# A change to a kernel

A Trainium2 kernel in raw Bass. Each change is traced through the code before it is run; then its result is given, and at the end why.

## The inputs

From the reference program:

~~~python
kernel_name = 'mk_conv_seq_d4_conv_nchw64_578b1a'
~~~

The reference program's inputs, by name, type and shape:

~~~text
x: float32 [4, 64, 64, 64]
L0_conv_dwh_w: float32 [64, 1, 3, 1]
L0_conv_dwh_b: float32 [64]
L0_conv_dww_w: float32 [64, 1, 1, 3]
L0_conv_dww_b: float32 [64]
L0_conv_conv_w: float32 [64, 64, 1, 1]
L0_conv_conv_b: float32 [64]
L0_conv_bn_g: float32 [64]
L0_conv_bn_b: float32 [64]
L0_conv_bn_m: float32 [64]
L0_conv_bn_v: float32 [64]
L0_conv_ln_g: float32 [64]
L0_conv_ln_b: float32 [64]
L0_conv_in_proj_w: float32 [256, 64]
L0_conv_convd_w: float32 [128, 1, 4]
L0_conv_convd_b: float32 [128]
L0_conv_x_proj_w: float32 [36, 128]
L0_conv_dt_proj_w: float32 [128, 4]
L0_conv_dt_proj_b: float32 [128]
L0_conv_A_log: float32 [128, 16]
L0_conv_Dp: float32 [128]
L0_conv_out_proj_w: float32 [64, 128]
L1_conv_hd_w: float32 [96, 64]
L1_conv_hm_in_w: float32 [384, 96]
L1_conv_hm_conv_w: float32 [192, 1, 4]
L1_conv_hm_conv_b: float32 [192]
L1_conv_hm_xproj_w: float32 [198, 192]
L1_conv_hm_dproj_w: float32 [192, 6]
L1_conv_hm_dproj_b: float32 [192]
L1_conv_hm_A_log: float32 [192, 96]
L1_conv_hm_D: float32 [192]
L1_conv_hm_out_w: float32 [96, 192]
L1_conv_hu_w: float32 [64, 96]
L1_conv_hn_gamma: float32 [64]
L1_conv_hn_beta: float32 [64]
L1_conv_hn_mean: float32 [64]
L1_conv_hn_var: float32 [64]
L1_conv_wd_w: float32 [96, 64]
L1_conv_wm_in_w: float32 [384, 96]
L1_conv_wm_conv_w: float32 [192, 1, 4]
L1_conv_wm_conv_b: float32 [192]
L1_conv_wm_xproj_w: float32 [198, 192]
L1_conv_wm_dproj_w: float32 [192, 6]
L1_conv_wm_dproj_b: float32 [192]
L1_conv_wm_A_log: float32 [192, 96]
L1_conv_wm_D: float32 [192]
L1_conv_wm_out_w: float32 [96, 192]
L1_conv_wu_w: float32 [64, 96]
L1_conv_wn_gamma: float32 [64]
L1_conv_wn_beta: float32 [64]
L1_conv_wn_mean: float32 [64]
L1_conv_wn_var: float32 [64]
L2_conv_w1: float32 [32, 64, 3, 3]
L2_conv_b1: float32 [32]
L2_conv_w2: float32 [9, 32, 1, 1]
L2_conv_b2: float32 [9]
L3_conv_in_proj_w: float32 [256, 64]
L3_conv_conv_w: float32 [128, 4]
L3_conv_conv_b: float32 [128]
L3_conv_x_proj_w: float32 [36, 128]
L3_conv_dt_proj_w: float32 [128, 4]
L3_conv_dt_proj_b: float32 [128]
L3_conv_A_log: float32 [128, 16]
L3_conv_D: float32 [128]
L3_conv_out_proj_w: float32 [64, 128]
L3_conv_proj_w: float32 [64, 64]
L3_conv_proj_b: float32 [64]
L3_conv_ln_g: float32 [64]
L3_conv_ln_b: float32 [64]
~~~

## The kernel

This version passes the check below. Parts that the changes do not touch are left out, as marked.

~~~python
from contextlib import ExitStack
import numpy as np
import concourse.bass as bass
from concourse import mybir
F32 = mybir.dt.float32
BF16 = mybir.dt.bfloat16
ALU = mybir.AluOpType
ACT = mybir.ActivationFunctionType
AX_X = mybir.AxisListType.X
B, C, H, W = 4, 64, 64, 64
L = H * W
NT = B * L
TOK = 512
# ... lines 14 to 16 left out
HT = TILES // 2
HIST = 3
# ... lines 19 to 21 left out
D = 128
NS = 16
RANK = 4
DX = 192
NX = 96
RX = 6
EX = 96
JB = DX // 64
SEQ = 64
NSEQ = TOK // SEQ
TB = 2 * SEQ
# ... lines 33 to 38 left out
def phase_conv_norm(nc, sem, ident_in, w, x, seq_s, hn_s):
    with ExitStack() as ctx:
        def sb(name, shape):
            return ctx.enter_context(nc.sbuf_tensor("a_" + name, shape, F32))
# ... lines 43 to 85 left out
        with nc.Block() as block:
# ... lines 87 to 120 left out
            def _(dve):
# ... lines 122 to 145 left out
                for g in range(2):
# ... lines 147 to 149 left out
                    for n in range(5):
                        last = v.tensor_scalar(tapw[q, n, q], convT[q, :], taps[q, n:n + 1], None, ALU.mult)
# ... lines 152 to 228 left out
def phase_mamba(nc, sem, ident_in, tag, w, u_s, res_s, out_s, reset, final):
    with ExitStack() as ctx:
        def sb(name, shape, dtype=F32):
            return ctx.enter_context(nc.sbuf_tensor(tag + name, shape, dtype))
# ... lines 233 to 262 left out
        half = sb("half", [C, 3])
# ... lines 264 to 268 left out
        xc = sb("xc", [D, 2, TOK])
# ... lines 270 to 289 left out
        py = ps("py", [128, 2, TOK])
        BANKS = 3
        AT = dict(conv=4, gates=6, rest=6, low=8, gated=5, out=15, silu_out=3, tanhs=3, high=5,
                  softplus=10, middle=8, log=12, squares=1, rsqrt=4, tanh_out=5, norm=4, steps=10,
                  out_final=10, in_proj0=0, in_proj1=1, gate_proj=2, x_proj=4, dt_proj=8,
                  out_proj=12, variance=12)
# ... lines 296 to 307 left out
        s_ready, s_done, s_out = sem(tag + "ready"), sem(tag + "tile_done"), sem(tag + "stored")
        s_xz, s_tanh, s_v, s_xc, s_gate = (sem(tag + n) for n in ("in_proj", "tanh", "conv", "xc", "gate"))
# ... lines 310 to 325 left out
        with nc.Block() as block:
# ... lines 327 to 368 left out
            def _(dve):
# ... lines 370 to 421 left out
                def gated(T, tp):
                    dve.wait_ge(s_y, (T + 1) * NS + GV)
                    v.tensor_tensor(yz[:], py[:, tp], gate[:, tp], ALU.mult).then_inc(s_yz, 1)
# ... lines 425 to 432 left out
                def product(i, p, r, n):
                    un, bank = i * NS + n, (r + n) % BANKS
                    dve.wait_ge(s_bb, un + 1)
                    v.tensor_tensor(pb[:, bank, :], pb[:, bank, :], dx[:, p], ALU.mult).then_inc(s_b, 1)
# ... lines 437 to 574 left out
            def _(pool):
                tt = nc.gpsimd.tensor_tensor
                pool.wait_ge(s_ready, 1)
                def steps(T, tp):
                    pool.wait_ge(s_sp, T + 1)
                    tt(dt[:, tp], dt[:, tp], sp[:], ALU.add).then_inc(s_dt, 1)
                    pool.wait_ge(s_dt, T + 1)
                    pool.wait_ge(s_xc, T + 1)
                    tt(dx[:, tp], dt[:, tp], xc[:, tp], ALU.mult).then_inc(s_dx, 1)
                def norm(T):
# ... lines 585 to 587 left out
                    tt(n3[:], n1[:], n2[:], ALU.mult).then_inc(s_pn, 1)
                def out_final(T, tp):
# ... lines 590 to 592 left out
                    tt(ot[:], n3[:], res[:, tp], ALU.add).then_inc(s_done, 1)
                steps(0, 0)
                for i, p, r, before, behind in tiles(pool):
                    for n in range(NS):
# ... lines 597 to 600 left out
                        tt(gv[:, n % GV, :], hs[:, n, :], cv[:, n % CV, :], ALU.mult).then_inc(s_g, 1)
# ... lines 602 to 611 left out
            def _(pe):
# ... lines 613 to 622 left out
                def in_proj(T, tp, m, first):
                    if m == 0:
                        pe.wait_ge(s_u[tp], T * 16 + (32 if tp == 0 else 16))
                        if not first:
                            pe.wait_ge(s_rest, T)
                    t.matmul(pf[:], tapw[:, m, :], u[:, tp, 2 * m:2 * m + TOK], start=(m == 0), stop=(m == 1))
                def gate_proj(T, tp, first):
                    if not first:
                        pe.wait_ge(s_act, 2 * T)
                    t.matmul(pg[:], gatew[:], u[0:C, tp, HIST:SLOT], start=True, stop=True).then_inc(s_xz, 1)
                def x_proj(T, tp):
                    pe.wait_ge(s_xc, T + 1)
                    t.matmul(pf[:], wbc[:].rearrange("p a n -> p (a n)"), xc[:, tp], start=True, stop=True).then_inc(s_rows, 1)
                def dt_proj(T, tp):
                    pe.wait_ge(s_gate, T + 1)
                    t.matmul(pg[:], wdt[:], xc[:, tp], start=True, stop=True).then_inc(s_dtp, 1)
                def out_proj(T, tp):
                    pe.wait_ge(s_yz, T + 1)
                    t.matmul(py[0:C, tp], outT[:], yz[:], start=True, stop=True).then_inc(s_o, 1)
# ... lines 642 to 701 left out
def phase_axis(nc, sem, ident_in, tag, w, x_s, pd_s, acc_s, vertical):
    with ExitStack() as ctx:
        def sb(name, shape, dtype=F32):
            return ctx.enter_context(nc.sbuf_tensor(tag + name, shape, dtype))
# ... lines 706 to 708 left out
        tri = sb("tri", [128, TB])
        mask = sb("mask", [128, JB * TB])
        ones = sb("ones", [JB, JB, TB])
# ... lines 712 to 726 left out
        low4 = sb("low4", [128, 16])
        mark = sb("mark", [1, 8])
        xt = sb("xt", [128, 2 * NSEQ * (HIST + SEQ)])
# ... lines 730 to 736 stand in the diff
        dt = rl
        dx = sb("dx", [128, JB, TB])
        dxs = sb("dxs", [128, 2, DX])
        sf = sb("sf", [128, JB * TB])
        sfx = ab
        rest = sf
        pieces = sb("pieces", [128, 3, JB * TB], BF16)
        bct = sb("bct", [128, 2, 2 * 2 * NX])
        lt = sb("lt", [128, 2, 2 * JQ, TB], BF16)
# ... lines 746 to 749 left out
        sm = sb("sm", [128, 2, 4, DX])
        held = sb("held", [128, 2, 8, DX])
        sent = sb("sent", [128, 2, 8, DX])
        tb = sb("tb", [128, 6, 2, TB])
        yb = sb("yb", [128, JB, 2, 64])
        yz = th[:].rearrange("p (j t) -> p j t", j=JB)
        if vertical:
# ... lines 757 to 768 left out
        s_ff, s_fe = sem(tag + "front_full"), sem(tag + "front_free")
        s_th, s_tz, s_act, s_ln, s_dt, s_sf, s_sfx = (sem(tag + n) for n in ("sig_x", "sig_z", "act_step", "log", "dt",
                                                                            "prefix", "suffix"))
        s_p1, s_rest, s_p2, s_pc = (sem(tag + n) for n in ("piece1", "piece_rest", "piece2", "piece3"))
        s_dx, s_dxt, s_e, s_c, s_r = (sem(tag + n) for n in ("dx", "dx_turned", "exponents", "c_made", "ratio_made"))
        s_x, s_z, s_wd, s_add, s_tr = (sem(tag + n) for n in ("products", "sums", "weighted", "added", "tree"))
        s_r0, s_res = sem(tag + "residual_step"), sem(tag + "residual")
# ... lines 776 to 778 left out
        s_da = sem(tag + "block_accumulated")
        s_img, s_st = sem(tag + "image_loaded"), sem(tag + "image_stored")
        PAIRS, GRP, UN = 96, 36, 24
        NT2 = NT // (2 * TB)
        BODY = 6
# ... lines 784 to 814 stand in the diff
        def ahead(what, g, n):
            return max([i + 1 for i, x in enumerate(SUMS[:SUMS.index((what, g, n))]) if x[1] == g] + [0])
        def own(P):
            return sum(1 for k in range(P) if k not in OTHER)
# ... lines 819 to 831 stand in the diff
        inT = raw[0:EX, 128:128 + 2 * DX]
        outw2 = raw[0:EX, 512:512 + 2 * DX].rearrange("e (j g d) -> e j g d", j=JB, g=2)
        upT = raw[0:EX, 1024:1024 + C]
# ... lines 835 to 843 left out
        if vertical:
# ... lines 845 to 847 left out
        with nc.Block() as block:
            @block.sync
            def _(sp):
                def ld(dst, src):
                    sp.dma_start(dst, src).then_inc(s_w, 16)
# ... lines 853 to 865 left out
                def load_x(at, half):
                    b2, row = at
                    for g in range(2):
                        q = slice(64 * g, 64 * g + 64)
                        src = x_s[:, g * HT * TOK:(g + 1) * HT * TOK].rearrange("c (b h w) -> c b h w", b=2, w=W)
                        if vertical:
                            src = src[:, bass.ds(b2, 1), :, bass.ds(row, NSEQ)].squeeze(1)
                            dst = xt3[q, HIST:HIST + SEQ, half * NSEQ:(half + 1) * NSEQ]
                        else:
                            src = src[:, bass.ds(b2, 1), bass.ds(row, NSEQ), :].squeeze(1)
                            dst = xt3[q, half * NSEQ:(half + 1) * NSEQ, HIST:HIST + SEQ]
                        sp.dma_start(dst, src).then_inc(s_xt, 16)
# ... lines 878 to 880 left out
                def val(x):
                    return x if isinstance(x, int) else sp.snap(x)
                def store_columns(G, made):
                    sp.wait_ge(s_fe, made)
                    ring = G % 2 * 8 if isinstance(G, int) else sp.snap((G & 1) * 8)
                    cols4 = acc_s.rearrange("p (b h w) -> p b h w", b=2, w=W)
                    sp.dma_start(cols4[:, bass.ds(val(upper(G, 3)), 1), :, bass.ds(val((G & 7) * 8), 8)].squeeze(1),
                                 stage[:, :, bass.ds(ring, 8)]).then_inc(s_st, 16)
                def load_image(T, p):
                    if not (isinstance(T, int) and T < 2):
                        sp.wait_ge(s_st, val(T * 16 - 16))
                    sp.dma_start(image[:, p, :], acc_s[:, bass.ds(val(T * TB), TB)]).then_inc(s_img, 16)
                def store_image(T, p):
                    sp.wait_ge(s_res, val(T + 2))
                    sp.dma_start(acc_s[:, bass.ds(val(T * TB), TB)], image[:, p, :]).then_inc(s_st, 16)
                def feed(m, k):
                    F = m * 8 + k
                    made, stored, used = val(F + 1), val(F * 96 + 96), val(F * GRP + GRP)
# ... lines 899 to 907 left out
                    sp.wait_ge(s_e, used)
                    for i in range(8):
                        sp.dma_start(lt[16 * i:16 * i + 16, k % 2],
# ... lines 911 to 919 stand in the diff
                        if not (isinstance(F, int) and F < 1):
                            load_image(F - 1, 1 - k % 2)
                for k in range(8):
                    feed(0, k)
                with sp.Fori(0, NT2 // 8 - 1) as m:
# ... lines 925 to 931 stand in the diff
                    load_image(NT2 - 1, 1)
                    store_image(NT2 - 1, 1)
                    sp.wait_ge(s_st, 16 * NT2)
                sp.wait_ge(s_xt, 32 * (NT2 // 4 + 1))
            @block.vector
            def _(dve):
# ... lines 938 to 951 left out
                v.tensor_copy(ones[:], ident[0:JB, 0:JB].unsqueeze(2).broadcast_to([JB, JB, TB]))
                step(v.tensor_tensor_scan(tri[:], mask[:, 0:TB], ident[:], 0.0, ALU.mult, ALU.add))
# ... lines 954 to 964 left out
                for g in range(2):
# ... lines 966 to 969 left out
                    last = v.tensor_copy(inz[q, :, q], pe_e[q, 0, DX:2 * DX].rearrange("p (j d) -> p j d", j=JB))
# ... lines 971 to 1003 left out
                def make_xc(F, q):
                    dve.wait_ge(s_th, F + 1)
                    v.tensor_tensor(xc[:, q].rearrange("p j t -> p (j t)"), pf[:, 0:JB * TB], th[:],
                                    ALU.mult).then_inc(s_fe, 1)
# ... lines 1008 to 1010 left out
                def make_gate(F, q):
                    dve.wait_ge(s_tz, F + 1)
                    v.tensor_tensor(gate[:, q], pf[:, 0:JB * TB], th[:], ALU.mult).then_inc(s_fe, 1)
                def gated(f, q):
                    dve.wait_ge(s_ff, f + 1)
                    v.tensor_tensor(th[:], pf[:, 0:JB * TB], gate[:, q],
                                    ALU.mult).then_inc(s_fe, 1)
                def product(T, par, P, bc_done):
# ... lines 1019 to 1033 left out
                    for m in range(2):
                        ins = v.scalar_tensor_tensor(
                            xr[:, P % 3, m * DX:(m + 1) * DX], cbuf[:, ch % 2, (n + m) % 16, :],
                            bct[:, par, g * 2 * NX + n + m:g * 2 * NX + n + m + 1], pdx[:, g * DX:(g + 1) * DX],
                            ALU.mult, ALU.mult)
                    ins.then_inc(s_x, 1)
                def dx_copy(F):
                    if not (isinstance(F, int) and F == 0):
                        dve.wait_ge(s_xo, F * len(OTHER))
                    v.tensor_copy(dxs[:].rearrange("p g d -> p (g d)"), pdx[:, 0:2 * DX]).then_inc(s_dxs, 1)
                def place(g, u, at):
# ... lines 1045 to 1051 stand in the diff
                        n = RINGED.index((g, u)) if u != KEPT[g][0] else None
                        if n is not None and n >= 3:
                            dve.wait_ge(s_add, T * NA + NA + summed("add", *RINGED[n - 3]))
                        elif not first and n is not None:
                            before = max(m for m in range(len(RINGED)) if m % 3 == n % 3)
                            dve.wait_ge(s_add, T * NA + summed("add", *RINGED[before]))
                        elif not first:
# ... lines 1059 to 1072 stand in the diff
                    if P % 8 == 0:
                        dve.wait_ge(s_r, T * GRP + 3 * ch + 5)
                    if P % 2 == 0:
                        room(T, g, u)
                    dve.wait_ge(s_z, T * PAIRS + P + 1)
                    for m in range(2):
                        ins = v.scalar_tensor_tensor(
                            place(g, u, (P % 2) * 2 + m), pz[:, P % 2, m * DX:(m + 1) * DX],
                            bct[:, par, g * 2 * NX + NX + n + m:g * 2 * NX + NX + n + m + 1],
# ... lines 1082 to 1084 left out
                make_xc(0, 0)
# ... lines 1086 to 1091 left out
                for d in range(9, 11):
                    last = make_decay(d)
                last.then_inc(s_dec, 1)
# ... lines 1095 to 1121 stand in the diff
                def ld(dst, src):
                    act.dma_start(dst, src).then_inc(s_w, 16)
                ld(inT, w["inT"])
# ... lines 1125 to 1141 left out
                def columns(F, gates):
                    act.wait_ge(s_xt, (F >> 2) * 32 + 32)
                    if gates is not None:
                        act.wait_ge(s_ff, gates)
                    a.activation(xs[:], xt3[:, :, bass.ds((F & 7) * 2, 2)].rearrange("p h s -> p s h"),
                                 ACT.Copy).then_inc(s_xs, 1)
                def sig_x(f):
                    act.wait_ge(s_ff, f + 1)
                    a.activation(th[:], pf[:, 0:JB * TB], ACT.Sigmoid).then_inc(s_th, 1)
                def sig_z(f):
                    act.wait_ge(s_ff, f + 1)
                    a.activation(th[:], pf[:, 0:JB * TB], ACT.Sigmoid).then_inc(s_tz, 1)
                def parts(f):
                    act.wait_ge(s_ff, f + 1)
                    a.activation(ab[:], pf[:, 0:JB * TB], ACT.Abs).then_inc(s_act, 1)
                    a.activation(rl[:], pf[:, 0:JB * TB], ACT.Relu).then_inc(s_fe, 1)
# ... lines 1158 to 1162 left out
                def bc_copy(f, q):
                    act.wait_ge(s_ff, f + 1)
                    a.activation(bct[:, q], pf[:, 0:4 * NX], ACT.Copy).then_inc(s_fe, 1)
                def piece1(F):
                    act.wait_ge(s_sfx, F + 1)
                    if not (isinstance(F, int) and F == 0):
                        act.wait_ge(s_pd, F * 96)
                    a.activation(pieces[:, 0], sfx[:], ACT.Copy).then_inc(s_p1, 1)
# ... lines 1171 to 1173 left out
                def out(T, f):
                    act.wait_ge(s_ff, f + 1)
                    if vertical:
                        act.wait_ge(s_st, (T >> 2) * 16 + 16)
                        a.activation(stage[:, :, bass.ds((T & 7) * 2, 2)].rearrange("p h w -> p w h"),
                                     pf[:, 0:TB].rearrange("p (w h) -> p w h", h=H),
                                     ACT.Identity, bias=bsc[:, 1:2], scale=bsc[:, 0:1]).then_inc(s_fe, 1)
                    else:
                        act.wait_ge(s_res, T + 1)
                        a.activation(to[:], pf[:, 0:TB], ACT.Identity, bias=bsc[:, 1:2],
                                     scale=bsc[:, 0:1]).then_inc(s_fe, 1)
                def c_group(T, ch, j, free):
                    G = 3 * ch + j
                    if free:
                        act.wait_ge(s_z, T * PAIRS + 8 * ch - 8)
# ... lines 1189 to 1192 left out
                def triangles(T, q, ch, part, bc_done, start=False):
# ... lines 1194 to 1196 left out
                    for P in mine[part:] if part == len(CUTS) - 1 else mine[part:part + 1]:
                        g, n, i = P // 48, (P % 48) * 2, SCALED.index(P)
                        if not start or i >= RING:
                            act.wait_ge(s_z, T * PAIRS + (SCALED[i - RING] + 1 if i >= RING else
# ... lines 1201 to 1205 left out
                def r_group(T, ch, j, free):
                    G = 3 * ch + j
                    if free:
                        act.wait_ge(s_wd, T * PAIRS + 8 * ch - 6)
# ... lines 1210 to 1212 left out
                if vertical:
                    columns(0, None)
                sig_x(0)
                parts(1)
                log(0)
                bc_copy(2, 0)
                act.wait_ge(s_asel, 1)
                piece1(0)
                piece2(0)
                sig_z(3)
                for d in range(13, 16):
                    last = a.activation(decay[:, :, :, d], asel.rearrange("p (m n) -> p m n", n=NX), ACT.Identity,
                                        scale=low4[:, d:d + 1])
                last.then_inc(s_dec, 1)
                for j in range(2):
# ... lines 1228 to 1279 stand in the diff
                pool.wait_ge(s_go, 1)
                def steps(F):
                    pool.wait_ge(s_ln, F + 1)
                    tt(dt[:], rl[:], ab[:], ALU.subtract).then_inc(s_dt, 1)
                def make_dx(F, q):
                    pool.wait_ge(s_dt, F + 1)
                    if not (isinstance(F, int) and F == 0):
                        pool.wait_ge(s_dxt, F)
                    tt(dx[:].rearrange("p j t -> p (j t)"), dt[:], xc[:, q].rearrange("p j t -> p (j t)"),
                       ALU.mult).then_inc(s_dx, 1)
                def suffix(F):
                    pool.wait_ge(s_sf, F + 1)
                    s3 = sf[:].rearrange("p (s l) -> p s l", l=SEQ)
                    tt(sfx[:].rearrange("p (s l) -> p s l", l=SEQ), s3,
                       s3[:, :, SEQ - 1:SEQ].broadcast_to([128, 2 * JB, SEQ]), ALU.subtract).then_inc(s_sfx, 1)
                def remainder(F):
                    pool.wait_ge(s_p1, F + 1)
                    tt(rest[:], sfx[:], pieces[:, 0], ALU.subtract).then_inc(s_rest, 1)
                def piece3(F):
                    pool.wait_ge(s_p2, F + 1)
                    tt(pieces[:, 2], rest[:], pieces[:, 1], ALU.subtract).then_inc(s_pc, 1)
                def residual(T, p, f):
                    slot = (T & 7) * 2
                    pool.wait_ge(s_fe, f + 1)
                    to3 = to[:].rearrange("p (s l) -> p s l", l=SEQ)
                    tt(to3, to3, xt3[:, bass.ds(slot, 2), HIST:HIST + SEQ], ALU.add).then_inc(s_r0, 1)
                    pool.wait_ge(s_r0, T + 1)
                    pool.wait_ge(s_img, T * 16 + 16)
                    tt(image[:, p, :], image[:, p, :], to[:], ALU.add).then_inc(s_res, 1)
                def add(T, g, u):
                    if (g, u) in CARRIER:
                        n = SENDS.index(CARRIER[g, u])
                        if not (isinstance(T, int) and T == 0 and n == 0):
                            pool.wait_ge(s_da, T * 16 * ND + n * 16)
                    pool.wait_ge(s_wd, T * PAIRS + g * 48 + 2 * u + 4)
                    if ahead("add", g, u):
# ... lines 1316 to 1329 stand in the diff
                        pool.wait_ge(s_dxs, T + 1)
                    pool.wait_ge(s_c, T * GRP + 3 * ch + 3)
                    c2 = cbuf[:, ch % 2, n % 16:n % 16 + 2, :]
                    tt(c2, c2, dxs[:, g:g + 1, :].broadcast_to([128, 2, DX]), ALU.mult).then_inc(s_xo, 1)
                def tree(T, g):
                    pool.wait_ge(s_add, T * NA + NA + ahead("tree", g, 0))
# ... lines 1336 to 1342 stand in the diff
                make_dx(0, 0)
                suffix(0)
                remainder(0)
                piece3(0)
                for d in range(11, 13):
# ... lines 1348 to 1382 stand in the diff
                pe.wait_ge(s_w, 16 * NW)
                t.matmul(pe_e[:, 0, 0:2 * DX], down2, inT, start=True, stop=True).then_inc(s_wps, 1)
                for kk in range(JB):
# ... lines 1386 to 1391 left out
                def front_bias(f, row):
                    if not (isinstance(f, int) and f == 0):
                        pe.wait_ge(s_fe, f)
                    t.matmul(pf[:, 0:JB * TB], brow[:, row, :], ones[:].rearrange("r j t -> r (j t)"), start=True,
                             stop=False, skip_group_check=True)
                def in_proj(F, f, k):
                    j, tap = k // 4, k % 4
                    if vertical:
# ... lines 1400 to 1408 left out
                    if k == 4 * JB - 1:
                        mm.then_inc(s_ff, 1)
                def dt_proj(q, k):
                    j, kk = k // JB, k % JB
                    mm = t.matmul(pf[:, j * TB:(j + 1) * TB], wdt[:, kk, j, :], xc[:, q, kk, :], start=False,
                                  stop=(kk == JB - 1), skip_group_check=True)
                    if k == JB * JB - 1:
                        mm.then_inc(s_ff, 1)
                def bc_proj(q, f, k):
                    g, kk = k // JB, k % JB
                    if k == 0:
                        pe.wait_ge(s_fe, f)
                    mm = t.matmul(pf[:, g * 2 * NX:(g + 1) * 2 * NX], xc[:, q, kk, :], wbc[:, kk, g, :],
                                  start=(kk == 0), stop=(kk == JB - 1))
                    if k == 2 * JB - 1:
                        mm.then_inc(s_ff, 1)
                def gate_proj(F, f, j):
                    if j == 0:
                        pe.wait_ge(s_fe, f)
                    if vertical:
                        xin = xs[:, :, HIST:HIST + SEQ]
                    else:
                        xin = xt3[:, bass.ds((F & 7) * 2, 2), HIST:HIST + SEQ]
                    mm = t.matmul(pf[:, j * TB:(j + 1) * TB].rearrange("p (s l) -> p s l", l=SEQ), inz[:, j, :], xin,
                                  start=True, stop=True)
                    if j == JB - 1:
                        mm.then_inc(s_ff, 1)
# ... lines 1436 to 1443 left out
                def turn_y(T, q, f, k):
                    j = k // 2
                    if k == 0:
                        pe.wait_ge(s_fe, f)
                        pe.wait_ge(s_add, T * NA + 2 * NA)
                    dst = pf[:, j * TB:(j + 1) * TB]
                    if k % 2 == 0:
                        t.matmul(dst, diag_d[:, j, :], xc[:, q, j, :], start=True, stop=False)
                    else:
                        mm = t.matmul(dst, yb[:, j].rearrange("p g d -> p (g d)"), ident[:], start=False, stop=True)
                        if k == 2 * JB - 1:
                            mm.then_inc(s_ff, 1)
                def out_proj(f, j):
                    if j == 0:
                        pe.wait_ge(s_fe, f)
                    mm = t.matmul(pf[:, 0:TB], wo[:, j, :], yz[:, j, :], start=(j == 0), stop=(j == JB - 1))
                    if j == JB - 1:
                        mm.then_inc(s_ff, 1)
                def fill(T, par, ch, j, b):
                    G = 3 * ch + j
# ... lines 1464 to 1466 left out
                    for h in range(2):
                        m = j * 4 + 2 * b + h
                        dst = pe_e[:, G % 2 * 2 + b, :].rearrange("p (n d) -> p n d", d=32)[:, :, 16 * h:16 * h + 16]
# ... lines 1470 to 1472 left out
                def sums(T, P):
                    if P in OTHER:
                        pe.wait_ge(s_xo, T * len(OTHER) + OTHER.index(P) + 1)
# ... lines 1476 to 1482 left out
                    pe.wait_ge(s_wd, T * PAIRS + P + 1)
# ... lines 1484 to 1490 left out
                front_bias(0, 0)
                for k in range(4 * JB):
                    in_proj(0, 0, k)
                front_bias(1, 1)
                for k in range(JB * JB):
                    dt_proj(0, k)
                for k in range(2 * JB):
                    bc_proj(0, 2, k)
                for j in range(JB):
                    gate_proj(0, 3, j)
                turn_dx(0, None)
                pe.wait_ge(s_lt[0], 128)
                pe.wait_ge(s_dec, 3)
                for ch, j in ((0, 0), (0, 1), (0, 2), (1, 0), (1, 1)):
                    for b in range(2):
# ... lines 1506 to 1522 stand in the diff
                                fill(T, par, ch + 2, j, b)
                            elif not last:
                                fill(F, q, ch - 10, j, b)
                        if P == 93 and not last:
                            turn_dx(F, T * OWN + OWN)
                        if P + 2 < PAIRS:
# ... lines 1529 to 1556 stand in the diff
            return ctx.enter_context(nc.sbuf_tensor("f_" + name, shape, dtype))
        def ps(name, shape):
            return ctx.enter_context(nc.psum_tensor("f_" + name, shape, F32))
# ... lines 1560 to 1576 left out
        sm = sb("sm", [128, BLK * 2])
# ... lines 1578 to 1610 left out
        with nc.Block() as block:
# ... lines 1612 to 1645 left out
            def _(dve):
# ... lines 1647 to 1666 left out
                for r in range(3):
                    q = slice(r * REP, r * REP + 2 * K9)
                    last = v.tensor_copy(sel[q], ident[q, q].rearrange("p (g n) -> p n g", g=2).unsqueeze(3)
# ... lines 1670 to 1687 left out
                def softmax(T):
                    dve.wait_ge(s_ex, T + 1)
                    v.tensor_reduce(sm[:], ex[:], AX_X, ALU.add).then_inc(s_d, 1)
                    dve.wait_ge(s_d, T * 5 + 3)
                    v.reciprocal(mx[:], sm[:]).then_inc(s_d, 1)
# ... lines 1693 to 1711 left out
                def product(T, n):
                    dve.wait_ge(s_wb, T * K9 + n + 1)
                    dve.wait_ge(s_sum, T * (K9 - 1) + max(n, 1))
                    v.tensor_tensor(pr[:, n, :].rearrange("p (r c) -> p r c", c=W),
                                    pw[:, n % 3, :].rearrange("p (r c) -> p r c", c=W),
                                    acc[:, bass.ds(row(T) + n // 3, ROWS), n % 3:n % 3 + W], ALU.mult).then_inc(s_pr, 1)
# ... lines 1718 to 1775 left out
            def _(pool):
                tt = nc.gpsimd.tensor_tensor
# ... lines 1778 to 1841 left out
def build(nc, ins, out):
# ... lines 1843 to 1850 left out
    def part(prefix):
# ... lines 1852 to 1918 left out
~~~

## The check

Each version is built for the chip and then run in the instruction-level simulator with its race detector on. The run must end, and the outputs must be finite and agree with the reference within bounds. A version can fail by a data race, a semaphore race, a deadlock, NaN or inf, wrong values, a read of memory that it has not written, or a refusal by the build. The simulator fills memory that was never written with NaN and refuses most reads of bytes that still belong to an earlier tile.

## Change 1, to the kernel above

~~~diff
--- before.py
+++ after.py
@@ -730,7 +730,7 @@
         if vertical:
             xs = sb("xs", [128, 2, HIST + SEQ])
         th = sb("th", [128, JB * TB])
-        xc = sb("xc", [128, 2, JB, TB])
+        xc = sb("xc", [128, 3, JB, TB])
         gate = sb("gate", [128, 2, JB * TB])
         ab = sb("ab", [128, JB * TB])
         rl = sb("rl", [128, JB * TB])
@@ -784,31 +784,47 @@
         TURNS = (NT2 - 2) // BODY
         TERM_S = (0, 0, 0, 1, 1, 1, 2, 2)
         TERM_A = (0, 1, 2, 0, 1, 2, 0, 1)
-        Y_AT, O_AT, X_AT, DT_AT, BC_AT, Z_AT = 2, 3, 4, 5, 6, 7
-        Y_SLOTS = {8: (0, 1), 9: (2, 3), 10: (4,), 11: (5,)}
-        X_SLOTS = {20: (0,), 21: (1,), 22: (2,), 23: (3,), 24: (4, 5), 25: (6, 7), 26: (8,), 27: (9,), 28: (10,), 29: (11,)}
-        DT_SLOTS = {33: (0, 1), 34: (2,), 35: (3,), 36: (4,), 37: (5,), 38: (6,), 39: (7,), 40: (8,)}
-        BC_SLOTS = {44: (0,), 45: (1,), 46: (2,), 47: (3,), 48: (4, 5)}
+        def steps_of(first, last):
+            if first:
+                return dict(X=4, DT=5, BC=6, Z=7)
+            return dict(Y=2, O=3) if last else dict(X=2, DT=3, BC=4, Y=5, O=6, Z=7)
+        X_BIAS, DT_BIAS = 7, 21
+        X_SLOTS = {8: (0,), 9: (1,), 10: (2,), 11: (3,), 12: (4,), 13: (5,), 14: (6, 7), 15: (8, 9), 16: (10,), 17: (11,)}
+        DT_SLOTS = {22: (0, 1), 23: (2,), 24: (3,), 25: (4,), 26: (5,), 27: (6,), 28: (7,), 29: (8,)}
+        BC_SLOTS = {41: (0,), 42: (1,), 43: (2,), 44: (3,), 45: (4, 5)}
+        Y_SLOTS = {57: (0, 1), 58: (2, 3), 59: (4,), 60: (5,)}
+        O_SLOTS = (63, 64, 65)
+        Z_SLOTS = (75, 76, 77)
+        XS_CH, SX_CH, DT_CH, BC_CH, P1_CH, P2_CH, O_CH, SZ_CH = 0, 2, 4, 6, 5, 6, 8, 9
+        STEPS_U, SUFFIX_U, REST_U, PIECE_U, RESID_U = 20, 23, 25, 28, 37
+        XC_P, PREFIX_P, GATED_P, GATE_P = 24, 44, 61, 82
         OTHER = [P for P in range(4, PAIRS) if P % 8 in (3, 5, 7)]
         WIDE = [P for P in range(PAIRS) if P % 2 == 1 and P not in OTHER]
         SCALED = [P for P in range(PAIRS) if P % 2 == 1]
         NS2, RING = len(SCALED), 6
+        THIRD, LEAD = (1, 2), 8
         OWN = PAIRS - len(OTHER)
         SENT = ((0, 2, 4, 6, 8, 10), (0, 2, 4, 6, 8))
         KEPT = [[u for u in range(UN) if u // 2 not in SENT[g]] for g in range(2)]
-        TREE_AT = (34, 47)
+        FOLD_AT = ((1, 3), (1, 22))
+        HELD_AT, TREE_AT = (33, 52), (36, 54)
         RINGED = [(g, u) for g in range(2) for u in KEPT[g][1:]]
-        SENDS = [(g, b) for g in range(2) for b in SENT[g][1:]]
         CARRIER = {}
-        for g, b in SENDS:
-            CARRIER[min((h, u) for h, u in RINGED if h * UN + u > g * UN + 2 * b + 1)] = (g, b)
+        for g in range(2):
+            for b in SENT[g][1:]:
+                CARRIER[min((h, u) for h, u in RINGED if h * UN + u > g * UN + 2 * b + 1)] = (g, b)
+            CARRIER[FOLD_AT[g]] = (g, None)
+        SENDS = [CARRIER[at] for at in sorted(CARRIER)]
+        BLOCKS = [x for x in SENDS if x[1] is not None]
         SUMS = []
-        for U in range(2 * UN):
+        for U in range(3 * UN):
             if (U // UN, U % UN) in RINGED:
                 SUMS.append(("add", U // UN, U % UN))
             for g in range(2):
+                if HELD_AT[g] == U:
+                    SUMS.append(("held", g, 0))
                 if TREE_AT[g] == U:
-                    SUMS += [("held", g, 0), ("held", g, 1), ("tree", g, 0)]
+                    SUMS.append(("tree", g, 0))
         NA, ND = len(SUMS), len(SENDS)
         def summed(what, g, n):
             return SUMS.index((what, g, n)) + 1
@@ -819,13 +835,13 @@
         def upper(i, bits):
             return i >> bits if isinstance(i, int) else (i >> bits).with_bounds(min_val=0, max_val=1)
         def bodies(eng):
-            yield 0, 0, 0, True, False
+            yield 0, 0, 0, 0, True, False
             with eng.Fori(0, TURNS) as m:
                 for k in range(1, BODY + 1):
-                    yield m * BODY + k, k % 2, m * (BODY // 2) + (k + 1) // 2, False, False
+                    yield m * BODY + k, k % 2, k % 3, m * (BODY // 2) + (k + 1) // 2, False, False
             for T in range(TURNS * BODY + 1, NT2):
-                yield T, T % 2, (T + 1) // 2, False, T == NT2 - 1
-        CUTS = (0, 1, 2)
+                yield T, T % 2, T % 3, (T + 1) // 2, False, T == NT2 - 1
+        CUTS = (0, 1)
         raw = cbuf[:].rearrange("p a n d -> p (a n d)")
         raw2 = rbuf[:].rearrange("p a n d -> p (a n d)")
         down2 = raw[0:EX, 0:128]
@@ -911,9 +927,9 @@
                                      pd_s[TERM_S[i]].rearrange("(m d) t -> d m t", d=16)).then_inc(s_lt[k % 2], 16)
                     if vertical:
                         if k == 5:
-                            store_columns(m * 2, val(m * 48 + 24 + O_AT + 1))
+                            store_columns(m * 2, val(m * 48 + 24 + 7))
                         if k == 1 and not isinstance(m, int):
-                            store_columns(m * 2 - 1, val(m * 48 + O_AT + 1))
+                            store_columns(m * 2 - 1, val(m * 48 + 7))
                     else:
                         if not (isinstance(F, int) and F < 2):
                             store_image(F - 2, k % 2)
@@ -925,7 +941,7 @@
                     for k in range(8):
                         feed(m + 1, k)
                 if vertical:
-                    store_columns(NT2 // 4 - 1, (NT2 - 1) * 6 + X_AT + 2)
+                    store_columns(NT2 // 4 - 1, (NT2 - 1) * 6 + 6)
                     sp.wait_ge(s_st, 16 * (NT2 // 4 + 2))
                 else:
                     store_image(NT2 - 2, 0)
@@ -1045,7 +1061,7 @@
                     if u in KEPT[g]:
                         return sm[:, g, at, :] if u == KEPT[g][0] else wr[:, RINGED.index((g, u)) % 3, at, :]
                     k, at = SENT[g].index(u // 2), u % 2 * 4 + at
-                    return held[:, g, at, :] if k == 0 else sent[:, SENDS.index((g, u // 2)) % 2, at, :]
+                    return held[:, g, at, :] if k == 0 else sent[:, BLOCKS.index((g, u // 2)) % 2, at, :]
                 def room(T, g, u):
                     first = isinstance(T, int) and T == 0
                     if u in KEPT[g]:
@@ -1059,14 +1075,14 @@
                             dve.wait_ge(s_add, T * NA + summed("tree", g, 0))
                     elif u % 2 == 0 and u // 2 == SENT[g][0]:
                         if not first:
-                            dve.wait_ge(s_add, T * NA + summed("held", g, 1))
+                            dve.wait_ge(s_add, T * NA + summed("held", g, 0))
                     elif u % 2 == 0:
-                        n = SENDS.index((g, u // 2))
+                        n = BLOCKS.index((g, u // 2))
                         if n >= 2:
-                            dve.wait_ge(s_da, T * 16 * ND + (n - 1) * 16)
+                            dve.wait_ge(s_da, T * 16 * ND + (SENDS.index(BLOCKS[n - 2]) + 1) * 16)
                         elif not first:
-                            before = max(m for m in range(ND) if m % 2 == n % 2)
-                            dve.wait_ge(s_da, T * 16 * ND - ND * 16 + (before + 1) * 16)
+                            before = [x for m, x in enumerate(BLOCKS) if m % 2 == n % 2][-1]
+                            dve.wait_ge(s_da, T * 16 * ND - ND * 16 + (SENDS.index(before) + 1) * 16)
                 def weighted(T, par, P):
                     g, n = P // 48, (P % 48) * 2
                     ch, u = P // 8, (P % 48) // 2
@@ -1095,27 +1111,27 @@
                 product(0, 0, 0, 3)
                 product(0, 0, 1, 3)
                 dx_copy(0)
-                for T, par, half, first, last in bodies(dve):
-                    F, q = T + 1, 1 - par
+                for T, par, third, half, first, last in bodies(dve):
+                    F, q, x3, x1, f_at = T + 1, 1 - par, (third + 1) % 3, (third + 2) % 3, steps_of(first, last)
                     base = T * 6
                     for P in range(PAIRS):
                         if P + 2 < PAIRS:
                             product(T, par, P + 2, None)
                         weighted(T, par, P)
                         if P + 2 >= PAIRS and not last:
-                            product(F, q, P + 2 - PAIRS, base + BC_AT + 1)
+                            product(F, q, P + 2 - PAIRS, base + f_at['BC'] + 1)
                         if P == PAIRS - 1 and not last:
                             dx_copy(F)
-                        if P == 12 and not first:
-                            gated(base + Y_AT, q)
+                        if P == GATED_P and not first:
+                            gated(base + f_at['Y'], q)
                         if not last:
-                            if P == 31:
-                                make_xc(F, q)
-                            if P == 54:
+                            if P == XC_P:
+                                make_xc(F, x3)
+                            if P == PREFIX_P:
                                 prefix(F)
-                            if P == 58:
+                            if P == GATE_P:
                                 make_gate(F, q)
-                gated((NT2 - 1) * 6 + X_AT, 1)
+                gated((NT2 - 1) * 6 + 4, 1)
             @block.scalar
             def _(act):
                 a = nc.scalar
@@ -1228,52 +1244,48 @@
                     c_group(0, 0, j, False)
                 for j in range(2):
                     r_group(0, 0, j, False)
-                for part in CUTS[0:2]:
-                    triangles(0, 0, 0, part, 3, True)
+                triangles(0, 0, 0, 0, 3, True)
                 c_group(0, 0, 2, False)
                 r_group(0, 0, 2, False)
-                triangles(0, 0, 0, 2, None, True)
-                for T, par, half, first, last in bodies(act):
-                    F, q = T + 1, 1 - par
+                triangles(0, 0, 0, 1, None, True)
+                for T, par, third, half, first, last in bodies(act):
+                    F, q, x3, x1, f_at = T + 1, 1 - par, (third + 1) % 3, (third + 2) % 3, steps_of(first, last)
                     base = T * 6
                     for ch in range(12):
                         if ch == 11:
                             if last:
                                 break
-                            TT, nx, free, slot, ready = F, 0, True, q, base + BC_AT + 1
+                            TT, nx, free, slot, ready = F, 0, True, q, base + f_at['BC'] + 1
                         else:
                             TT, nx, free, slot, ready = T, ch + 1, not (first and ch == 0), par, None
                         fresh = first and ch == 0
                         c_group(TT, nx, 0, free)
                         r_group(TT, nx, 0, free)
-                        triangles(TT, slot, nx, 0, ready, fresh)
                         c_group(TT, nx, 1, False)
                         r_group(TT, nx, 1, False)
-                        triangles(TT, slot, nx, 1, None, fresh)
-                        if ch == 2 and not first:
-                            out(T - 1, base + O_AT)
-                        if not last:
-                            if ch == 5:
-                                parts(base + DT_AT)
-                            if ch == 6:
-                                bc_copy(base + BC_AT, q)
-                            if ch == 7:
-                                piece1(F)
+                        triangles(TT, slot, nx, 0, ready, fresh)
                         c_group(TT, nx, 2, False)
                         r_group(TT, nx, 2, False)
-                        triangles(TT, slot, nx, 2, None, fresh)
+                        triangles(TT, slot, nx, 1, None, fresh)
                         if not last:
-                            if ch == 0 and vertical:
+                            if ch == XS_CH and vertical:
                                 columns(F, 4 if first else base + 2)
-                            if ch == 3:
-                                sig_x(base + X_AT)
-                            if ch == 5:
+                            if ch == SX_CH:
+                                sig_x(base + f_at["X"])
+                            if ch == DT_CH:
+                                parts(base + f_at["DT"])
                                 log(F)
-                            if ch == 6:
-                                sig_z(base + Z_AT)
-                            if ch == 7:
+                            if ch == BC_CH:
+                                bc_copy(base + f_at["BC"], q)
+                            if ch == P1_CH:
+                                piece1(F)
+                            if ch == P2_CH:
                                 piece2(F)
-                out(NT2 - 1, (NT2 - 1) * 6 + X_AT + 1)
+                            if ch == SZ_CH:
+                                sig_z(base + f_at["Z"])
+                        if ch == O_CH and not first:
+                            out(T - 1, base + f_at["O"])
+                out(NT2 - 1, (NT2 - 1) * 6 + 5)
             @block.gpsimd
             def _(pool):
                 tt = nc.gpsimd.tensor_tensor
@@ -1316,14 +1328,14 @@
                         pool.wait_ge(s_add, T * NA + NA + ahead("add", g, u))
                     tt(sm[:, g], sm[:, g], wr[:, RINGED.index((g, u)) % 3], ALU.add).then_inc(s_add, 1)
                 def send(g, b):
-                    nc.gpsimd.dma_start(held[:, g].rearrange("p a d -> p (a d)"),
-                                        sent[:, SENDS.index((g, b)) % 2].rearrange("p a d -> p (a d)"),
+                    src, dst = (held[:, g, 4:8], held[:, g, 0:4]) if b is None else \
+                        (sent[:, BLOCKS.index((g, b)) % 2], held[:, g])
+                    nc.gpsimd.dma_start(dst.rearrange("p a d -> p (a d)"), src.rearrange("p a d -> p (a d)"),
                                         accum_op=ALU.add).then_inc(s_da, 16)
                 def add_held(T, g):
-                    pool.wait_ge(s_da, T * 16 * ND + (1 + max(n for n in range(ND) if SENDS[n][0] == g)) * 16)
-                    for n in range(2):
-                        pool.wait_ge(s_add, T * NA + NA + ahead("held", g, n))
-                        tt(sm[:, g], sm[:, g], held[:, g, 4 * n:4 * n + 4], ALU.add).then_inc(s_add, 1)
+                    pool.wait_ge(s_da, T * 16 * ND + SENDS.index((g, None)) * 16 + 16)
+                    pool.wait_ge(s_add, T * NA + NA + ahead("held", g, 0))
+                    tt(sm[:, g], sm[:, g], held[:, g, 0:4], ALU.add).then_inc(s_add, 1)
                 def product(T, P):
                     g, n, ch = P // 48, (P % 48) * 2, P // 8
                     if P == OTHER[0]:
@@ -1336,7 +1348,7 @@
                     tt(sm[:, g, 0:2], sm[:, g, 0:2], sm[:, g, 2:4], ALU.add).then_inc(s_tr, 1)
                     pool.wait_ge(s_tr, T * 2 + g + 1)
                     if not (isinstance(T, int) and T == 0):
-                        pool.wait_ge(s_ff, T * 6 + Y_AT + 1)
+                        pool.wait_ge(s_ff, T * 6 + (3 if isinstance(T, int) and T == NT2 - 1 else 6))
                     tt(yb[:, :, g, :], sm[:, g, 0].rearrange("p (j d) -> p j d", j=JB),
                        sm[:, g, 1].rearrange("p (j d) -> p j d", j=JB), ALU.add).then_inc(s_add, 1)
                 steps(0)
@@ -1348,35 +1360,41 @@
                     last = nc.gpsimd.tensor_scalar(decay[:, :, :, d], asel.rearrange("p (m n) -> p m n", n=NX),
                                                    low4[:, d:d + 1], None, ALU.mult)
                 last.then_inc(s_dec, 1)
-                for T, par, half, first, last in bodies(pool):
-                    F, q = T + 1, 1 - par
+                for T, par, third, half, first, last in bodies(pool):
+                    F, q, x3, x1, f_at = T + 1, 1 - par, (third + 1) % 3, (third + 2) % 3, steps_of(first, last)
                     for U in range(48):
                         g, u = U // UN, U % UN
                         if not last:
-                            if U == 24:
+                            if U == STEPS_U:
                                 steps(F)
-                                make_dx(F, q)
-                            if U == 27:
+                                make_dx(F, x3)
+                            if U == SUFFIX_U:
                                 suffix(F)
-                            if U == 30:
+                            if U == REST_U:
                                 remainder(F)
-                            if U == 32:
+                            if U == PIECE_U:
                                 piece3(F)
                         for P in OTHER:
-                            if max((P - 7) // 2, 0) == U:
+                            if max((P - LEAD) // 2, 0) == U:
                                 product(T, P)
                         if (g, u) in RINGED:
                             add(T, g, u)
                         if (g, u) in CARRIER:
                             send(*CARRIER[g, u])
-                        for h in range(2):
-                            if TREE_AT[h] == U:
-                                add_held(T, h)
-                                tree(T, h)
-                        if U == 10 and not first and not vertical:
-                            residual(T - 1, 1 - par, T * 6 + O_AT)
+                        if U == HELD_AT[0]:
+                            add_held(T, 0)
+                        if U == TREE_AT[0]:
+                            tree(T, 0)
+                        if U + 2 * UN == HELD_AT[1] and not first:
+                            add_held(T - 1, 1)
+                        if U + 2 * UN == TREE_AT[1] and not first:
+                            tree(T - 1, 1)
+                        if U == RESID_U and not first and not vertical:
+                            residual(T - 1, 1 - par, T * 6 + f_at['O'])
+                add_held(NT2 - 1, 1)
+                tree(NT2 - 1, 1)
                 if not vertical:
-                    residual(NT2 - 1, 1, (NT2 - 1) * 6 + X_AT + 1)
+                    residual(NT2 - 1, 1, (NT2 - 1) * 6 + 5)
             @block.tensor
             def _(pe):
                 t = nc.tensor
@@ -1506,17 +1524,17 @@
                         fill(0, 0, ch, j, b)
                 sums(0, 0)
                 sums(0, 1)
-                for T, par, half, first, last in bodies(pe):
-                    F, q = T + 1, 1 - par
+                for T, par, third, half, first, last in bodies(pe):
+                    F, q, x3, x1, f_at = T + 1, 1 - par, (third + 1) % 3, (third + 2) % 3, steps_of(first, last)
                     base = T * 6
                     for P in range(PAIRS):
                         ch, at = P // 8, P % 8
                         if P == 84 and not last:
                             pe.wait_ge(s_lt[q], half * 128 + 128)
-                        if at in (2, 3) and ch + 1 < 12:
-                            fill(T, par, ch + 1, 2, at - 2)
-                        elif at in (2, 3) and not last:
-                            fill(F, q, 0, 2, at - 2)
+                        if at in THIRD and ch + 1 < 12:
+                            fill(T, par, ch + 1, 2, THIRD.index(at))
+                        elif at in THIRD and not last:
+                            fill(F, q, 0, 2, THIRD.index(at))
                         if at >= 4:
                             j, b = (at - 4) // 2, at % 2
                             if ch + 2 < 12:
@@ -1529,28 +1547,28 @@
                             sums(T, P + 2)
                         elif not last:
                             sums(F, P + 2 - PAIRS)
+                        if not last:
+                            if P == X_BIAS:
+                                front_bias(base + f_at["X"], 0)
+                            for k in X_SLOTS.get(P, ()):
+                                in_proj(F, base + f_at["X"], k)
+                            if P == DT_BIAS:
+                                front_bias(base + f_at["DT"], 1)
+                            for k in DT_SLOTS.get(P, ()):
+                                dt_proj(x3, k)
+                            for k in BC_SLOTS.get(P, ()):
+                                bc_proj(x3, base + f_at["BC"], k)
                         if not first:
                             for k in Y_SLOTS.get(P, ()):
-                                turn_y(T - 1, q, base + Y_AT, k)
-                            if P in (13, 14, 15):
-                                out_proj(base + O_AT, P - 13)
-                        if not last:
-                            if P == 19:
-                                front_bias(base + X_AT, 0)
-                            for k in X_SLOTS.get(P, ()):
-                                in_proj(F, base + X_AT, k)
-                            if P == 32:
-                                front_bias(base + DT_AT, 1)
-                            for k in DT_SLOTS.get(P, ()):
-                                dt_proj(q, k)
-                            for k in BC_SLOTS.get(P, ()):
-                                bc_proj(q, base + BC_AT, k)
-                            if P in (51, 52, 53):
-                                gate_proj(F, base + Z_AT, P - 51)
+                                turn_y(T - 1, x1, base + f_at["Y"], k)
+                            if P in O_SLOTS:
+                                out_proj(base + f_at["O"], O_SLOTS.index(P))
+                        if not last and P in Z_SLOTS:
+                            gate_proj(F, base + f_at["Z"], Z_SLOTS.index(P))
                 for k in range(2 * JB):
-                    turn_y(NT2 - 1, 1, (NT2 - 1) * 6 + X_AT, k)
+                    turn_y(NT2 - 1, (NT2 - 1) % 3, (NT2 - 1) * 6 + 4, k)
                 for j in range(JB):
-                    out_proj((NT2 - 1) * 6 + X_AT + 1, j)
+                    out_proj((NT2 - 1) * 6 + 5, j)
 def phase_filter(nc, sem, ident_in, w, acc_s, x_s, slots_s):
     with ExitStack() as ctx:
         def sb(name, shape, dtype=F32):
~~~

### Trace

1. Hunks in order.
   - `xc` goes from 2 to 3 slots.
   - The step constants become `steps_of`, with new slot tables, `THIRD` and `LEAD`. `FOLD_AT`, `HELD_AT = (33, 52)` and `TREE_AT = (36, 54)` appear. `SENDS`, `BLOCKS` and `SUMS` are rebuilt.
   - `bodies` also yields T % 3. `CUTS` has two parts.
   - SP: the `s_fe` thresholds of `store_columns`.
   - DVE: `place` and `room` index `BLOCKS`; xc, prefix and gate work moves.
   - ACT: triangles in two parts; the front steps move.
   - Pool: `send` with b None folds `held` upper into lower; one `add_held` sum per g; the g = 1 held and tree sums move into the next tile.
   - PE: fills, projections, `turn_y` and `out_proj` move.

2. Front numbering. The prologue uses f = 0 to 3. T = 0 uses X, DT, BC, Z = 4 to 7. T = 1 has base 6 and uses X = 8, DT = 9, BC = 10, Y = 11, O = 12, Z = 13. T = 63 has base 378 and uses Y = 380, O = 381, then 382 and 383 after the loop. The numbering is contiguous. PE order in a tile is X (P 8 to 17), DT (22 to 29), BC (41 to 45), Y (57 to 60), O (63 to 65), Z (75 to 77), the order of the numbers. Closed.

3. Thirds and halves. NT = 16384, TB = 128, so NT2 = 64 and TURNS = 62 // 6 = 10. The loop covers T = 1 to 60 and the tail T = 61 to 63. With BODY = 6, k % 2 and k % 3 equal T % 2 and T % 3. `x3` = (T+1) % 3, and `x1` = (T+2) % 3 = (T-1) % 3. `turn_y(T - 1, x1, ...)` therefore reads the slot that `make_xc(T-1)` wrote. Closed.

4. `store_columns`. Tile 8m+4 has base 48m+24 and O = base+6, freed at `s_fe` >= base+7, which is `m * 48 + 24 + 7`. The last one has f = 63*6+5, so +6. It agrees.

5. `columns(F, 4 if first else base + 2)`: at T = 0 the gate step 3 is done at `s_ff` 4. At T = 1 the gate step is 7, done at 8 = 6+2. Closed.

6. Does the earlier fill (`THIRD = (1, 2)`) block PE? At P = 8ch+1 the fill of group 3(ch+1)+2 reuses the bank of group 3(ch+1). `r_group(ch+1, 0)` waits `s_wd` >= 8ch+2. `sums` waits `s_wd` >= P+1 for a two-deep `pz`, so `s_wd` appears to start at 2, and 8ch+2 then means weighted through 8ch-1. Their sums were issued by iteration 8ch-3. The fill's own wait is left out; nothing printed closes a cycle here.

7. The pool's sums: which sequence does `SUMS` describe? `SENT[0]` holds blocks 0, 2, 4, 6, 8, 10, so KEPT[0] = 2, 3, 6, 7, 10, 11, ..., 23, and RINGED for g = 0 is 3, 6, 7, 10, ..., 23: 11 entries. For g = 1, KEPT = 2, 3, 6, 7, 10, 11, 14, 15, 18 to 23, so RINGED has 13 entries, at U = 27, 30, 31, 34, 35, and so on to 47. Four held and tree entries join: NA = 28. Indices: add (0,3) is 0, add (0,6) is 1, add (0,7) is 2, held 0 is 14, tree 0 is 17, the last add (U = 47) is 25, held 1 is 26, tree 1 is 27.

8. The issue order on Pool. In tile 0, `if U + 2 * UN == HELD_AT[1] and not first` is skipped, so 26 sums increment `s_add`. In tile 1 at U = 3, `add(1, 0, 3)` comes: sum 27. At U = 4 (4 + 48 = 52), `add_held(0, 1)`: sum 28. At U = 6 the code runs `if (g, u) in RINGED: add(T, g, u)` first, and only afterwards `if U + 2 * UN == TREE_AT[1]` calls `tree(T - 1, 1)`. `SUMS`, however, ranks held 1 and tree 1 of tile 0 as 27 and 28 and the two adds of tile 1 as 29 and 30. The program interleaves them otherwise.

9. Does a wait use the displaced numbers? The add's lines are
   `if ahead("add", g, u):`
   `pool.wait_ge(s_add, T * NA + NA + ahead("add", g, u))`.
   The constant must be settled first. For T = 0, `add(0, 0, 6)` has `ahead` = 1 and waits for NA + 1 after only one sum, so `s_add` must begin with at least NA. The passing `turn_y` waits `T * NA + 2 * NA` for tile T's complete sums, that is (T+1)*NA sums plus NA; a larger start would let it pass early. So the start is NA; the increment itself is in left-out lines. `s_wd` shows the same kind of start.

10. Values without that start. `add(1, 0, 3)`: `ahead` = 0, no wait. `add_held(0, 1)`: `ahead("held", 1, 0)` = 26, the count is 27, it passes, provided its `s_da` wait is met: the g = 1 fold sits at U = 24 + 22 = 46 of tile 0, so it was sent. The count becomes 28. `add(1, 0, 6)`: the wait is 1*28 + 1 = 29, and the count is 28.

11. Can anything else raise `s_add`? Each printed increment of it is in `add`, `add_held` and `tree`, all on Pool. The next one in Pool's program is the waiting add itself, or lies behind it: `tree(0, 1)` follows in the same U. The Trainium skill calls GpSimd's queue strict FIFO, so the tree cannot pass. The wait for 29 is never met. In SBUF terms, DVE then stops in `room`: (0, 10) is n = 3 and waits for `summed("add", 0, 3)` = 1, threshold 29 as well. PE and ACT run dry behind `s_wd`.

12. Could a race come sooner? `turn_y(0, ...)` in tile 1 needs 28 sums, reached at `add_held(0, 1)` before `tree(0, 1)`, which would let PE read `yb` early. But it sits at P = 57; `sums` waits `s_wd`, and DVE is stuck near P = 20. That early read is not reached.

13. The fold `held[:, g, 4:8]` into `held[:, g, 0:4]` is carried at (1, 3) for g = 0, which is U = 27, before held 0 at U = 33. `add` waits for all earlier `s_da`, so the fold follows the earlier accumulates. Closed.

14. Weighing: the numbering of front steps, slots and stores holds. The pool wait in tile 1 at U = 6 asks for a count one above what its own queue can have produced, on every schedule. The remaining doubt is the unseen start of `s_add`. The forecast is a hang in the first phase that runs `phase_axis`.

Verdict before the run: it deadlocks (chance of passing: 8 in 100).

### Result

The version deadlocked.

~~~text
DeadlockException: Deadlock detected!
simulate(): machine quiescent with 39 timeline(s) still parked — deadlock:
  core 0 I-12610: parked on SemWait { wait: SyncWait { sync_type: semaphore, id: 129, ant_name: Some("h_exponents"), wait_mode: sem_ge_imm, wait_value: Some(86), wait_reg: None }, receive_overhead_ns: 8 }
  core 0 I-16856: parked on SemWait { wait: SyncWait { sync_type: semaphore, id: 130, ant_name: Some("h_c_made"), wait_mode: sem_ge_imm, wait_value: Some(15), wait_reg: None }, receive_overhead_ns: 35 }
[cut]
~~~

## Trying a fix

`h_c_made` 15 is `3 * ch + 3` at `ch` 4: `product(0, 35)` on Pool, U = 13. `h_exponents` 86 is likely ACT's `c_group(0, 4, 1)`: 14 above a start of 72, which `feed`'s `used` implies. The list is cut. PE would fill that group at P = 22, but stops at P = 21: `front_bias` waits `s_fe` 5, which `make_xc` supplies at `XC_P` = 24. That follows `weighted(24)`, hence `sums` 24, issued at P = 22. A cycle. `XC_P` must be at most `DT_BIAS` + 2; moving it leaves PE's tables alone. Hidden behind it, steps 8 to 11 hold: tile 0's tree must precede tile 1's `add(1, 0, 3)`; both g = 1 sums therefore go to U = 50.

~~~diff
--- before.py
+++ after.py
@@ -798,5 +798,5 @@
         XS_CH, SX_CH, DT_CH, BC_CH, P1_CH, P2_CH, O_CH, SZ_CH = 0, 2, 4, 6, 5, 6, 8, 9
         STEPS_U, SUFFIX_U, REST_U, PIECE_U, RESID_U = 20, 23, 25, 28, 37
-        XC_P, PREFIX_P, GATED_P, GATE_P = 24, 44, 61, 82
+        XC_P, PREFIX_P, GATED_P, GATE_P = 22, 44, 61, 82
         OTHER = [P for P in range(4, PAIRS) if P % 8 in (3, 5, 7)]
         WIDE = [P for P in range(PAIRS) if P % 2 == 1 and P not in OTHER]
@@ -808,5 +808,5 @@
         KEPT = [[u for u in range(UN) if u // 2 not in SENT[g]] for g in range(2)]
         FOLD_AT = ((1, 3), (1, 22))
-        HELD_AT, TREE_AT = (33, 52), (36, 54)
+        HELD_AT, TREE_AT = (33, 50), (36, 50)
         RINGED = [(g, u) for g in range(2) for u in KEPT[g][1:]]
         CARRIER = {}
~~~

At DVE P = 22 every needed sum is issued before PE's wait at P = 21, and `sig_x` needs PE only through P = 18. The other front steps keep the same bound. At U = 2 of the next tile held and tree run as sums 27 and 28, before `add` at U = 3, matching `SUMS`. `NA` stays 28 and no buffer grows. Left-out waits and a race from the moved residual or prefix remain the risk. Chance of passing: 72 in 100.

The patched version passed the check.

The pass shows `XC_P` = 22 and U = 50 sufficient together; neither edit ran alone, and the patched version was not run on a chip. Both faults as recounted are cured: the first cycle is opened and the sums follow `SUMS`. Given up is slack: the g = 1 held sum moves two steps nearer its fold at U = 46, the tree four. By the printed lines `DT_BIAS` = 22 would also open the cycle, but it was not run. For the wait of step 10 alone, the tree need only precede `add(1, 0, 6)`; U = 50 also keeps the order of `SUMS`. The start of 72 is a guess at left-out lines.

## Why change 1 failed

A front step that waits for `pf` to be freed may rely only on sums its engine issued earlier, and a wait on `s_add`, whose number comes from `SUMS`, must have that many sums able to run before it. Both rules come from the code; the Trainium skill adds that matmuls stay in program order, so a chip would hang too. Before the change, `make_xc` stood at 31 against a bias at 32, with sums issued through 34, and `TREE_AT` ended at 47, inside its tile.

The trace in hindsight. Right outcome by a wrong cause: the run stops in tile 0, before the tile 1 wait of steps 8 to 11. Step 14's "The numbering of front steps, slots and stores holds" is true of the numbering, but says nothing of where `make_xc` stands against the wait at `DT_BIAS`. Step 2 checked the order of numbers alone and skipped `front_bias`'s `s_fe` wait. The Pool count of steps 7 to 11 recounts correctly (26, 27, 28 against 29), so a second hang is likely, though no run showed it; it rests on the unprinted start of `s_add`. Step 6 rested on left-out lines.

To carry over. When slot tables of a software pipeline move, check for each front step that every engine on the way to the release of the shared buffer can get there using only the sums and fills the waiting engine issued before its wait; here PE runs two pairs ahead.
